# A change to a kernel

A Trainium2 kernel in raw Bass. Each change is traced through the code before it is run; then its result is given, and at the end why.

## The inputs

From the reference program:

~~~python
kernel_name = 'mk_rec_standalone_d1_rec_r8_3b5bcd'
_drawn_inputs = setup_inputs
def setup_inputs(seed: int=0):
    np.random.seed(seed)
    _w = jnp.asarray
    def _rec_inputs():
        import jax
        import jax.numpy as jnp
        _rk = jax.random.key(seed)
        r_user_indices = jax.random.randint(jax.random.fold_in(_rk, 1), (2048,), 0, 1000, jnp.int32)
        return r_user_indices
    r_user_indices = _rec_inputs()
    def _L0_rec_setup():
        import jax, jax.numpy as jnp
        import numpy as np
        U, I, D, L, NNZ = (1000, 2000, 64, 2, 96000)
        N = U + I
        key = jax.random.key(seed)
        ks = jax.random.split(key, 10)
        return {'user_indices': jnp.arange(U, dtype=jnp.int64) if jax.config.jax_enable_x64 else jnp.arange(U, dtype=jnp.int32), 'item_indices': jnp.arange(I, dtype=jnp.int32), 'adj_rows': jax.random.randint(ks[0], (NNZ,), 0, N, dtype=jnp.int32), 'adj_cols': jax.random.randint(ks[1], (NNZ,), 0, N, dtype=jnp.int32), 'adj_vals': jax.random.uniform(ks[2], (NNZ,), dtype=jnp.float32), 'user_emb': 0.1 * jax.random.normal(ks[3], (U, D), dtype=jnp.float32), 'item_emb': 0.1 * jax.random.normal(ks[4], (I, D), dtype=jnp.float32), 'gc_W': 0.05 * jax.random.normal(ks[5], (L, D, D), dtype=jnp.float32), 'gc_b': jnp.zeros((L, D), dtype=jnp.float32), 'bi_W': 0.05 * jax.random.normal(ks[6], (L, D, D), dtype=jnp.float32), 'bi_b': jnp.zeros((L, D), dtype=jnp.float32)}
    _L0_rec_all = _L0_rec_setup()
    _L0_rec_in = {k: v for k, v in _L0_rec_all.items() if k in ('item_indices', 'adj_rows', 'adj_cols', 'adj_vals', 'user_emb', 'item_emb', 'gc_W', 'gc_b', 'bi_W', 'bi_b')}
    del _L0_rec_all
    return {'r_user_indices': r_user_indices, 'L0_rec_item_indices': _L0_rec_in['item_indices'], 'L0_rec_adj_rows': _L0_rec_in['adj_rows'], 'L0_rec_adj_cols': _L0_rec_in['adj_cols'], 'L0_rec_adj_vals': _L0_rec_in['adj_vals'], 'L0_rec_user_emb': _L0_rec_in['user_emb'], 'L0_rec_item_emb': _L0_rec_in['item_emb'], 'L0_rec_gc_W': _L0_rec_in['gc_W'], 'L0_rec_gc_b': _L0_rec_in['gc_b'], 'L0_rec_bi_W': _L0_rec_in['bi_W'], 'L0_rec_bi_b': _L0_rec_in['bi_b']}
def setup_inputs(seed=0):
    import zlib
    import numpy as np
    out = dict(_drawn_inputs(seed))
    spreads = {'L0_rec_gc_b': (0.0, 0.1), 'L0_rec_bi_b': (0.0, 0.1)}
    factors = {}
    for name, (base, spread) in spreads.items():
        noise = np.random.default_rng([zlib.crc32(name.encode()), seed]).standard_normal(out[name].shape)
        drawn = base * np.exp(spread * noise) if base else spread * noise
        out[name] = jnp.asarray(drawn.astype(out[name].dtype))
    for name, factor in factors.items():
        out[name] = (out[name] * factor).astype(out[name].dtype)
    return out
~~~

## The kernel

This version passes the check below. Parts that the changes do not touch are left out, as marked.

~~~python
from contextlib import ExitStack
import concourse.bass as bass
from concourse import mybir
ALU = mybir.AluOpType
ACT = mybir.ActivationFunctionType
AX = mybir.AxisListType
F32 = mybir.dt.float32
BF16 = mybir.dt.bfloat16
I32 = mybir.dt.int32
U32 = mybir.dt.uint32
I16 = mybir.dt.int16
P = 128
BANK = 512
BATCH = 16
ROUND = 12582912.0
BIG = 8193.0
CB = 125
RB = 60
CHUNK = 500
def build(nc, user_idx, item_idx, adj_rows, adj_cols, adj_vals, user_emb, item_emb,
          gc_W, gc_b, bi_W, bi_b, out):
    NU, NI = user_idx.shape[0], item_idx.shape[0]
    D = user_emb.shape[1]
    L = gc_W.shape[0]
    N = NU + NI
    GRAPH = user_emb.shape[0] + item_emb.shape[0]
    UT = NU // P
    IT = -(-NI // P)
    GT = UT + IT
    LAST = NI - (IT - 1) * P
    NT = -(-N // CB)
    NCOL = NT * CB
    ET = adj_rows.shape[0] // P
    NB1 = GRAPH // CB
    NB2 = GRAPH // RB
    NBATCH = -(-ET // BATCH)
    EP = NBATCH * BATCH
    THIRDS = -(-NBATCH // BATCH)
    SLOTS = THIRDS * BATCH
    GW = 8
    NG = -(-NB2 // GW)
    GROUPS = [(a, min(GW, NB2 - a)) for a in range(0, NB2, GW)]
    THIRD_OF = [min(g // 2, THIRDS - 1) for g in range(NG)]
    SPAN = [(16 * h, (16 if h < THIRDS - 1 else NB2 - 16 * h)) for h in range(THIRDS)]
    PAIRS3 = (NB2 - 16 * (THIRDS - 1)) // 2
    F1 = 5
    F2 = F1 - 1
    PLACE = 64
    SQ = GRAPH // CHUNK
    HALF_BANK = GW
    LATE = 3
    HELD = 4
    SPILLED = NB1 - 2 - HELD
    CH = [(a, min(CHUNK, NCOL - a)) for a in range(0, NCOL, CHUNK)]
    NCH = len(CH)
    Q = 4
    QC = NI // Q
    HQ = Q // 2
    TG = 4
    NTG = GT // TG
    NMG = -(-NT // GW)
    OB = 8
    assert 2 * D == P and L == 2 and GRAPH == NB1 * CB == NB2 * RB and N <= OB * BANK
    assert NBATCH % 2 == 1 and NB1 % 2 == 0 and SLOTS > NBATCH and SPILLED % 2 == 0
    with ExitStack() as ctx:
        def sb(name, shape, dt=F32):
            return ctx.enter_context(nc.sbuf_tensor(name, shape, dt))
        def sem(name):
            return ctx.enter_context(nc.semaphore(name))
        class Arena:
            def __init__(self, name, words):
                self.mem, self.at, self.words = sb(name, [P, words]), 0, words
            def take(self, shape, dt=F32):
                n = 1
                for s in shape:
                    n *= s
                w = n if dt in (F32, I32) else -(-n // 2)
                v = self.mem[:, self.at:self.at + w]
                self.at += w
                assert self.at <= self.words, (self.at, self.words)
                if dt != F32:
                    v = v.bitcast(dt)[:, 0:n]
                names = "abcdefg"[:len(shape)]
                if len(shape) > 1:
                    v = v.rearrange(f"p ({' '.join(names)}) -> p {' '.join(names)}", **dict(zip(names, shape)))
                return v
            def reuse(self):
                self.at = 0
        ps = ctx.enter_context(nc.psum_tensor("ps", [P, 8, BANK], F32))
        spill = nc.dram_tensor("spilled_blocks", [SPILLED, P, GRAPH], F32, kind="Internal").ap()
        table = nc.dram_tensor("ego_table", [NCOL, D], F32, kind="Internal").ap()
# ... lines 92 to 99 left out
        ones = sb("ones", [P, P], BF16)
        count = sb("count", [P, P], BF16)
        zeros = sb("zeros", [P, BANK], BF16)
        iota_s = sb("iota_s", [P, P + 1, 2], I16)
        iota_1 = sb("iota_1", [P, P, 2], I16)
        iota_b = sb("iota_b", [P, NB2 + 1, 2], BF16)
        mask_1 = sb("mask_1", [P, NB1, BATCH], BF16)
        mask_2 = sb("mask_2", [P, NB2, SLOTS], BF16)
        rows_i = sb("rows_i", [P, ET], I32)
        cols_i = sb("cols_i", [P, ET], I32)
        vals = sb("vals", [P, ET])
        rank1 = sb("rank1", [P, EP], I16)
        rank2 = sb("rank2", [P, NB1, SLOTS], I16)
        rk = sb("rk", [P, 2, BATCH])
# ... lines 114 to 118 left out
        below = sb("below", [P, 1])
        work = sb("work", [P, 2, GRAPH])
# ... lines 121 to 134 left out
        HB = BATCH // 2
        work_mem = Arena("work_mem", 18870)
        slots1 = work_mem.take([NB1, F1, SLOTS], BF16)
        onehot_slot = work_mem.take([2, HB, P, 2], BF16)
        spread2 = work_mem.take([2, NB2 * F2, BATCH], BF16)
        spread1 = spread2[:, :, 0:NB1 * F1, :]
        bins2 = work_mem.take([2, NB2, SLOTS], BF16)
        scan2 = work_mem.take([NB2, SLOTS], BF16)
        slots2 = work_mem.take([2, F2, NB2], BF16)
        place_c = work_mem.take([NB2], I16)
        place_r = work_mem.take([NB2], I16)
        onehot_c = work_mem.take([2, PAIRS3, P, 2], BF16)
        onehot_r = work_mem.take([RB, 2 * PAIRS3], BF16)
        valued = work_mem.take([2, RB, 3, 2 * PAIRS3], BF16)
        matched = work_mem.take([2, BATCH, NB2], BF16)
        bins1 = bins2.rearrange("p a b c -> p (a b c)")[:, 0:2 * NB1 * BATCH].rearrange("p (a b c) -> p a b c", a=2, b=NB1)
        scan1 = scan2.rearrange("p b c -> p (b c)")[:, 0:2 * NB1 * BATCH].rearrange("p (a b c) -> p a b c", a=2, b=NB1)
        work_mem.reuse()
        stack = work_mem.take([NCOL])
        emb2 = work_mem.take([NCOL])
        late = work_mem.take([LATE, GRAPH])
        zb = sb("zb", [P, 2, CHUNK])
        lk = sb("lk", [P, 2, BANK])
        s_iota = zb[:, :, :].rearrange("p a b -> p (a b)")[:, 0:BANK]
        res = work
        junk = held_mem.mem[:, 0:NI // 2].bitcast(BF16)
        names = """idx_loaded w_loaded edges_loaded consts_ready zeroed pool_ready gathered prep_done
            l1_bins rank_rounded l1_rank l1_rank_read l1_slots l1_scattered l1_stored
            tr_ready tr_copied nm_ready nm_copied pads_zeroed
            l2_bins l2_rank l2_rank_read l2_slots l2_scattered l2_stored
            l3_places l3_onehot l3_ready l3_built l3_stored lhs_ready side_zeroed side_added
            flag_parts flag_vec flag_sum flag_ready table_written
            s_counted s_staged s_gathered s_scaled s_onehot s_summed s_side
            stack_zeroed side_ready stack_ready z_ready zb_ready lk_ready e_ready e_copied emb1_copied
            nm2_ready nm2_copied score_ready max_parts max_ready exp_ready ln_ready shift_ready
            left_ready right_ready""".split()
        S = {n: sem(n) for n in names}
        stored_out = [sem("stored_out0"), sem("stored_out1")]
        block_saved = [sem("block_saved0"), sem("block_saved1")]
        NSLOT = 2 + HELD + LATE
        block_back = [sem(f"block_back{i}") for i in range(NSLOT)]
        ORDER = [NB1 - 2, NB1 - 1] + list(range(SPILLED, NB1 - 2)) + list(range(SPILLED))
        NRES = 2 + HELD
        def ring(i):
            s = i % NSLOT
            if s < 2:
                return work[:, s, :]
            if s < NRES:
                return held[:, s - 2, :]
            return late[:, s - NRES, :]
        def side_piece(q):
            return ps[(q % 2) * D:(q % 2) * D + D, q // 2, 0:CHUNK]
        def at(x, k=1):
            return bass.ds(x, k)
        block = ctx.enter_context(nc.Block())
        @block.sync
        def _(sp):
            with nc.allow_non_contiguous_dma("small loads across partitions"):
                sp.dma_start(cols_i[:, :], adj_cols.rearrange("(p t) -> p t", p=P)).then_inc(S["edges_loaded"], 16)
# ... lines 194 to 204 left out
            with sp.Fori(0, (SPILLED) // 2) as pair:
                k = 2 * pair
                for j in range(2):
                    sp.wait_ge(S["l3_stored"], k * NG + NG * (j + 1))
                    sp.dma_start(spill[at(k + j), :, :].rearrange("a p c -> p (a c)"), work[:, j, :]).then_inc(block_saved[j], 16)
            for k in range(SPILLED, NB1 - 2):
                sp.wait_ge(S["l3_stored"], NG * (k + 1))
                sp.dma_start(held[:, k - SPILLED, :], work[:, k % 2, :]).then_inc(block_saved[k % 2], 16)
            def bring_back(i):
                if i >= NRES and i < NSLOT:
                    sp.wait_ge(S["l3_built"], NB1 * NG)
                if i >= NSLOT:
                    sp.wait_ge(S["side_added"], NB1 + 1 + i - NSLOT)
                sp.dma_start(ring(i), spill[ORDER[i]]).then_inc(block_back[i % NSLOT], 16)
# ... lines 219 to 222 left out
            def fallback(l):
                sp.wait_ge(S["nm_copied"], NMG)
                if l:
                    sp.wait_ge(S["nm2_copied"], NCH)
                sp.dma_start(table.rearrange("(t p) d -> p t d", p=CB), ego_nm[0:CB, :, :]).then_inc(S["table_written"], 16)
# ... lines 228 to 242 left out
        def _(pool):
            ready = S["consts_ready"]
            nc.gpsimd.memset(ones[:, :], 1.0)
            nc.gpsimd.memset(count[:, :], -1.0)
            nc.gpsimd.memset(ident[:, :], 0.0)
            nc.gpsimd.memset(fold[:, :], 0.0)
            nc.gpsimd.memset(s_zero[:, :], 0)
            nc.gpsimd.memset(zeros[:, :], 0.0)
            nc.gpsimd.memset(one_f[:, :], 1.0)
            nc.gpsimd.memset(below[:, :], 1.0 - BIG)
            nc.gpsimd.memset(mask_1[:, :, :], 1.0)
            nc.gpsimd.memset(wblk[:, :, :], 0.0).then_inc(S["zeroed"], 1)
            pool.wait_ge(S["zeroed"], 1)
            nc.gpsimd.memset(mask_1[:, :, 0:1], 0.0)
            nc.gpsimd.affine_select(out=count[:, :], in_=count[:, :], compare_op=ALU.is_ge, fill=0.0,
                                    base=0, pattern=[[-1, P]], channel_multiplier=1)
# ... lines 259 to 261 left out
                           allow_small_or_imprecise_dtypes=True)
            nc.gpsimd.iota(iota_s[:, :, :], pattern=[[1, P + 1], [0, 2]], base=0, channel_multiplier=0,
                           allow_small_or_imprecise_dtypes=True).then_inc(ready, 1)
            pool.wait_ge(ready, 1)
            nc.gpsimd.affine_select(out=count[:, :], in_=count[:, :], compare_op=ALU.not_equal, fill=BIG - 1,
                                    base=0, pattern=[[-1, P]], channel_multiplier=1).then_inc(ready, 1)
            nc.gpsimd.memset(mask_2[:, :, :], 1.0)
            nc.gpsimd.affine_select(out=ident[:, :], in_=ident[:, :], compare_op=ALU.not_equal, fill=1.0,
                                    base=0, pattern=[[-1, P]], channel_multiplier=1)
            nc.gpsimd.affine_select(out=fold[:, :], in_=fold[:, :], compare_op=ALU.not_equal, fill=1.0,
                                    base=0, pattern=[[-1, D]], channel_multiplier=1).then_inc(ready, 1)
            pool.wait_ge(ready, 3)
            nc.gpsimd.memset(mask_2[:, :, 0:1], 0.0)
            nc.gpsimd.affine_select(out=fold[:, :], in_=fold[:, :], compare_op=ALU.not_equal, fill=1.0,
                                    base=-D, pattern=[[-1, D]], channel_multiplier=1).then_inc(ready, 1)
            pool.wait_ge(S["idx_loaded"], 48)
            for t in range(GT):
                n = LAST if t == GT - 1 else P
                src = user_emb if t < UT else item_emb
# ... lines 281 to 283 left out
            def hand_over(k, j):
                nc.gpsimd.tensor_copy(lhs[0:CB, j, :], ego_nm[0:CB, at(k), :].rearrange("p a d -> p (a d)")).then_inc(S["lhs_ready"], 1)
            pool.wait_ge(S["nm_copied"], NMG)
            hand_over(0, 0)
            hand_over(1, 1)
            with pool.Fori(1, (NB1) // 2) as pair:
                k = 2 * pair
                for j in range(2):
                    pool.wait_ge(S["side_added"], k + (j - 1))
                    hand_over(k + j, j)
            def fallback(l):
                if l:
                    pool.wait_ge(S["lk_ready"], l * NCH)
                nc.gpsimd.iota(s_iota, pattern=[[1, BANK]], base=0, channel_multiplier=0,
                               allow_small_or_imprecise_dtypes=True).then_inc(S["s_counted"], 1)
# ... lines 299 to 312 left out
        def _(pe):
            mm = nc.tensor.matmul
            def rank1_of(m, j):
                pe.wait_ge(S["l1_bins"], 2 * m + 2)
                flat = lambda x: x.rearrange("p b c -> p (b c)")
                if isinstance(m, int):
                    if m >= 2:
                        pe.wait_ge(S["l1_rank_read"], m - 1)
                else:
                    pe.wait_ge(S["l1_rank_read"], m - 1)
                mm(ps[:, 4 + j, 0:NB1 * BATCH], ones[:, :], flat(scan1[:, j]), start=True, stop=False)
                mm(ps[:, 4 + j, 0:NB1 * BATCH], count[:, :], flat(bins1[:, j]), start=False, stop=True).then_inc(S["l1_rank"], 1)
            def scatter1(m, j, first=False):
                pe.wait_ge(S["l1_slots"], m + 1)
                if not first:
                    pe.wait_ge(S["l1_stored"], m - 1)
                for t in range(BATCH):
                    x = mm(ps[:, 6 + j, 0:NB1 * F1], onehot_slot[:, j, t // 2, :, t % 2], spread1[:, j, :, t], start=(t == 0), stop=(t == BATCH - 1))
                x.then_inc(S["l1_scattered"], 1)
            pe.wait_ge(S["consts_ready"], 2)
            rank1_of(0, 0)
            rank1_of(1, 1)
# ... lines 335 to 338 left out
                m = 2 * pair
                rank1_of(m + 1, 1)
                scatter1(m, 0)
                rank1_of(m + 2, 0)
                scatter1(m + 1, 1)
            scatter1(NBATCH - 1, 0)
            pe.wait_ge(S["consts_ready"], 4)
            pe.wait_ge(S["gathered"], 16 * GT)
            pe.wait_ge(S["l1_stored"], NBATCH)
            pe.wait_ge(S["l1_rank_read"], NBATCH)
            for g in range(NTG):
                for i in range(TG):
                    t = g * TG + i
# ... lines 352 to 359 left out
            for g in range(NMG):
                for i in range(min(GW, NT - g * GW)):
                    a = (g * GW + i) * CB
                    x = nc.tensor.transpose(ps[0:CB, g, i * D:(i + 1) * D], emb01[0:D, a:a + CB], ident[0:D, 0:D])
                x.then_inc(S["nm_ready"], 1)
            pe.wait_ge(S["nm_copied"], NMG)
            def rank2_of(c, j, h, first=False):
                if h == 0:
                    pe.wait_ge(S["l2_bins"], 2 * c + 2)
                if not (first and h == 0):
                    pe.wait_ge(S["l2_rank_read"], THIRDS * c + h)
                for b in range(BATCH // HALF_BANK):
                    s = slice(h * BATCH + b * HALF_BANK, h * BATCH + (b + 1) * HALF_BANK)
                    o = ps[:, 4 + b, 0:NB2 * HALF_BANK].rearrange("p (b c) -> p b c", b=NB2)
                    mm(o, ones[:, :], scan2[:, :, s], start=True, stop=False)
                    x = mm(o, count[:, :], bins2[:, j, :, s], start=False, stop=True)
                x.then_inc(S["l2_rank"], 1)
            def scatter2(c, j, h, first=False):
                pe.wait_ge(S["l2_slots"], THIRDS * c + (h + 1))
                if h == 0 and not first:
                    pe.wait_ge(S["l2_stored"], c)
                w = (j + h) % 2
                for t in range(BATCH):
                    x = mm(ps[:, 3, 0:NB2 * F2], onehot_slot[:, w, t // 2, :, t % 2], spread2[:, w, :, t],
                           start=(h == 0 and t == 0), stop=(h == THIRDS - 1 and t == BATCH - 1))
                x.then_inc(S["l2_scattered"], 1)
            def level3(k, j, g, early):
                a, n = GROUPS[g]
                w = (j + g) % 2
                h = THIRD_OF[g]
                u = (j + h) % 2
                pe.wait_ge(S["l3_ready"], k * THIRDS + (h + 1))
                if not (early and g < 2):
                    pe.wait_ge(S["l3_stored"], k * NG + (g - 1))
                for b in range(n):
                    i = a + b - SPAN[h][0]
                    for v in range(3):
                        x = mm(ps[:, 6 + w, b * RB:(b + 1) * RB], onehot_c[:, u, i // 2, :, i % 2], valued[:, u, :, v, i],
                               start=(v == 0), stop=(v == 2))
                x.then_inc(S["l3_built"], 1)
            def add_side(k, j):
                pe.wait_ge(S["l3_stored"], (k + 1) * NG)
                pe.wait_ge(S["lhs_ready"], k + 1)
                for q in range(SQ):
                    x = mm(side_piece(q), lhs[0:CB, j, :], work[0:CB, j, q * CHUNK:(q + 1) * CHUNK],
                           start=False, stop=True, skip_group_check=True)
                x.then_inc(S["side_added"], 1)
            def step(c, j, l2=True, l3=True, add=True, first=False):
                if l2:
                    rank2_of(c, j, 0, first)
                if add:
                    add_side(c - 2, j)
                for h in range(THIRDS):
                    if l2 and h + 1 < THIRDS:
                        rank2_of(c, j, h + 1, first)
                    if l3:
                        for g in range(NG):
                            if THIRD_OF[g] == h:
                                level3(c - 1, 1 - j, g, isinstance(c, int) and c == 1)
                    if l2:
                        scatter2(c, j, h, first)
            for q in range(SQ):
                mm(side_piece(q), zeros[:, 0:D], zeros[:, 0:CHUNK], start=True, stop=True)
            step(0, 0, l3=False, add=False, first=True)
            step(1, 1, add=False)
            with pe.Fori(1, (NB1) // 2) as pair:
                c = 2 * pair
                step(c, 0)
                step(c + 1, 1)
            step(NB1, 0, l2=False)
            pe.wait_ge(S["flag_vec"], 1)
            pe.wait_ge(S["l2_rank_read"], NB1 * THIRDS)
            mm(ps[0:1, 4, 0:1], over[:, 2:3], one_f[:, :], start=True, stop=True).then_inc(S["flag_sum"], 1)
            step(NB1 + 1, 1, l2=False, l3=False)
            pe.wait_ge(S["flag_ready"], 1)
            overflow = pe.value_load(flag[0:1, 0:1])
            def fallback(l):
                pe.wait_ge(S["side_ready"], (l + 1) * SQ)
                def add_tile(t, first):
                    for b in range(OB):
                        pe.wait_ge(S["s_onehot"], t * OB + (l * ET * OB + b + 1))
                        if b == 0:
                            pe.wait_ge(S["s_scaled"], t + (l * ET + 1))
                        mm(ps[0:D, b, :], s_gv[:, :], lk[:, b % 2, :], start=first, stop=True,
                           skip_group_check=True).then_inc(S["s_summed"], 1)
                add_tile(0, True)
                with pe.Fori(1, ET) as t:
# ... lines 447 to 465 left out
                def z_of(k):
                    a, w = CH[k]
                    n = l * NCH + k
                    pe.wait_ge(S["stack_ready"], n + 1)
                    if n >= 2:
                        pe.wait_ge(S["zb_ready"], n - 1)
                    mm(ps[:, 4 + k % 2, 0:w], wT[:, l, :], stack[:, a:a + w], start=True, stop=True).then_inc(S["z_ready"], 1)
# ... lines 473 to 502 left out
        def _(dve):
            v = nc.vector
            done = [0]
            def chain(ins):
                done[0] += 1
                ins.then_inc(S["prep_done"], 1)
                dve.wait_ge(S["prep_done"], done[0])
# ... lines 510 to 531 left out
            def batch(m, k=1):
                return bass.ds(m * BATCH, k * BATCH)
            def along(x, shape, axis):
                return x.unsqueeze(axis).to_broadcast(shape)
            def paired(x):
                return x.rearrange("p (t c) -> p t c", c=2) if len(x.shape) == 2 else x.rearrange("p b (t c) -> p b t c", c=2)
            def bins_of(m, j):
                o = [P, NB1, HB, 2]
                v.tensor_tensor(paired(bins1[:, j]), along(iota_b[:, 0:NB1, :], o, 2), along(paired(cbin[:, batch(m)]), o, 1), ALU.is_equal).then_inc(S["l1_bins"], 1)
            def scan_of(m, j):
                dve.wait_ge(S["l1_bins"], 2 * m + 1)
                v.tensor_tensor_scan(scan1[:, j].rearrange("p b c -> p (b c)"), mask_1[:, :, :].rearrange("p b c -> p (b c)"),
                                     bins1[:, j].rearrange("p b c -> p (b c)"), 0.0, ALU.mult, ALU.add).then_inc(S["l1_bins"], 1)
            def read_rank(m, j):
                dve.wait_ge(S["l1_rank"], m + 1)
                v.tensor_reduce(rank1[:, batch(m)], ps[:, 4 + j, 0:NB1 * BATCH].rearrange("p (b c) -> p c b", c=BATCH),
                                AX.X, ALU.max).then_inc(S["l1_rank_read"], 1)
            def batch_step(m, j, first=False, last=False):
                read_rank(m, j)
                if not last:
                    bins_of(m + 1, 1 - j)
                if not first:
                    dve.wait_ge(S["l1_scattered"], m - 1)
                times_fields(spread1[:, j], bins1[:, j], NB1, pay[:, :, batch(m)], F1)
                if not last:
                    scan_of(m + 1, 1 - j)
                dve.wait_ge(S["l1_rank_read"], m + 1)
                slot_onehot(j, rank1[:, batch(m)], iota_1[:, :, :]).then_inc(S["l1_slots"], 1)
            def slot_onehot(w, rank, iota):
                o = [P, HB, P, 2]
                return v.tensor_tensor(onehot_slot[:, w], along(iota, o, 1), along(paired(rank), o, 2), ALU.is_equal)
            def times_fields(out, bins, nb, fields, nf):
                o = [P, nb, nf, BATCH]
                v.tensor_tensor(out.rearrange("p (b f) c -> p b f c", f=nf), along(bins, o, 2), along(fields, o, 1), ALU.mult)
# ... lines 566 to 568 left out
            batch_step(1, 1, first=True)
            with dve.Fori(1, (NBATCH - 1) // 2) as pair:
                m = 2 * pair
                batch_step(m, 0)
                batch_step(m + 1, 1)
            batch_step(NBATCH - 1, 0, last=True)
            dve.wait_ge(S["consts_ready"], 4)
            dve.wait_ge(S["l1_stored"], NBATCH)
            dve.wait_ge(S["l1_scattered"], NBATCH)
            def col_bin(c, f):
                return slots1[:, bass.ds(c, 1), f, :].rearrange("p a c -> p (a c)")
            def bins2_of(c, j):
                v.tensor_tensor(paired(bins2[:, j]), along(iota_b[:, 1:NB2 + 1, :], [P, NB2, SLOTS // 2, 2], 2),
                                along(paired(col_bin(c, 0)), [P, NB2, SLOTS // 2, 2], 1), ALU.is_equal).then_inc(S["l2_bins"], 1)
                dve.wait_ge(S["l2_bins"], 2 * c + 1)
                v.tensor_tensor_scan(scan2.rearrange("p b c -> p (b c)"), mask_2[:, :, :].rearrange("p b c -> p (b c)"),
                                     bins2[:, j].rearrange("p b c -> p (b c)"), 0.0, ALU.mult, ALU.add).then_inc(S["l2_bins"], 1)
            def spread_of(c, j, h, first):
                w = (j + h) % 2
                if not (first and h < 2):
                    dve.wait_ge(S["l2_scattered"], c * THIRDS + (h - 1))
                s = slice(h * BATCH, (h + 1) * BATCH)
                fields = slots1[:, bass.ds(c, 1), 1:F1, s].rearrange("p a f c -> p (a f) c")
                times_fields(spread2[:, w], bins2[:, j, :, s], NB2, fields, F2)
            def slots2_of(c, j, h):
                w = (j + h) % 2
                dve.wait_ge(S["l2_rank_read"], c * THIRDS + (h + 1))
                r = rank2[:, bass.ds(c, 1), h * BATCH:(h + 1) * BATCH].rearrange("p a c -> p (a c)")
                v.tensor_copy(r, rk[:, w, :]).then_inc(S["rank_rounded"], 1)
                dve.wait_ge(S["rank_rounded"], c * THIRDS + (h + 1))
                slot_onehot(w, r, iota_s[:, 1:P + 1, :]).then_inc(S["l2_slots"], 1)
            def places_of(k, j):
                dve.wait_ge(S["l2_stored"], k + 1)
                bits = slots2[:, j, 0, :].bitcast(I16)
                v.tensor_scalar(place_c, bits, P - 1, None, ALU.bitwise_and)
                v.tensor_scalar(place_r, bits, 7, None, ALU.logical_shift_right).then_inc(S["l3_places"], 1)
            def level3(k, j, h, early):
                a, n = SPAN[h]
                u = (j + h) % 2
                if h == 0:
                    places_of(k, j)
                if not (early and h < 2):
                    dve.wait_ge(S["l3_built"], k * NG + (4 - NG, 0, 2)[h])
                s, t = slice(a, a + n), slice(0, n // 2)
                if h == 0:
                    dve.wait_ge(S["l3_places"], k + 1)
                if not (early and h == 0):
                    dve.wait_ge(S["l3_ready"], k * THIRDS + h)
                v.tensor_tensor(paired(onehot_r[:, :, 0:n]), along(iota_s[:, PLACE:PLACE + RB, :], [P, RB, n // 2, 2], 2),
                                along(paired(place_r[:, s]), [P, RB, n // 2, 2], 1), ALU.is_equal).then_inc(S["l3_onehot"], 1)
                v.tensor_tensor(onehot_c[:, u, t], along(iota_s[:, 0:P, :], [P, n // 2, P, 2], 1),
                                along(paired(place_c[:, s]), [P, n // 2, P, 2], 2), ALU.is_equal)
                dve.wait_ge(S["l3_onehot"], k * THIRDS + (h + 1))
                o = [P, RB, 3, n]
                v.tensor_tensor(valued[:, u, :, :, 0:n], along(onehot_r[:, :, 0:n], o, 2),
                                along(slots2[:, j, 1:F2, s], o, 1), ALU.mult).then_inc(S["l3_ready"], 1)
            def step(c, j, l2=True, l3=True, first=False, early=False, more=True):
                if l2:
                    spread_of(c, j, 0, first)
                for h in range(THIRDS):
                    if l3:
                        level3(c - 1, 1 - j, h, early)
                    if l2:
                        if h + 1 < THIRDS:
                            spread_of(c, j, h + 1, first)
                        slots2_of(c, j, h)
                if l2 and more:
                    bins2_of(c + 1, 1 - j)
            bins2_of(0, 0)
            step(0, 0, l3=False, first=True)
            step(1, 1, early=True)
            with dve.Fori(1, (NB1 - 2) // 2) as pair:
                c = 2 * pair
                step(c, 0)
# ... lines 643 to 650 left out
            dve.wait_ge(parts, 1)
            v.tensor_scalar(worst[:, 0:1], worst[:, 0:1], 1.0 - BIG, None, ALU.add).then_inc(parts, 1)
            dve.wait_ge(parts, 2)
            v.tensor_tensor(over[:, 0:1], worst[:, 0:1], worst[:, 1:2], ALU.max)
            v.tensor_tensor(over[:, 1:2], worst[:, 2:3], worst[:, 3:4], ALU.max).then_inc(parts, 1)
            dve.wait_ge(parts, 3)
            v.tensor_scalar(over[:, 0:1], over[:, 0:1], P + 0.5, None, ALU.is_gt)
            v.tensor_scalar(over[:, 1:2], over[:, 1:2], GRAPH - 0.5, None, ALU.is_gt).then_inc(parts, 1)
            dve.wait_ge(parts, 4)
            v.tensor_tensor(over[:, 2:3], over[:, 0:1], over[:, 1:2], ALU.add).then_inc(S["flag_vec"], 1)
# ... lines 661 to 666 left out
                def stage(t):
                    v.tensor_copy(s_col[:, :], cols_i[:, bass.ds(t, 1)])
                    v.tensor_copy(s_rv[:, 0:1], rows_i[:, bass.ds(t, 1)])
                    v.tensor_copy(s_rv[:, 1:2], vals[:, bass.ds(t, 1)]).then_inc(S["s_staged"], 1)
                def products(t, first):
                    n = t + (l * ET + 1)
                    dve.wait_ge(S["s_staged"], n)
                    dve.wait_ge(S["s_gathered"], n * 16)
                    v.tensor_scalar(s_gv[:, :], s_g[:, :], s_rv[:, 1:2], None, ALU.mult).then_inc(S["s_scaled"], 1)
                    for b in range(OB):
                        if not (first and b < 2):
                            dve.wait_ge(S["s_summed"], t * OB + (l * ET * OB + b - 1))
                        v.tensor_scalar(lk[:, b % 2, :], s_iota, s_rv[:, 0:1], -float(b * BANK), ALU.subtract, ALU.is_equal).then_inc(S["s_onehot"], 1)
                    dve.wait_ge(S["s_summed"], t * OB + (l * ET * OB + OB))
# ... lines 681 to 702 left out
                def mult(k):
                    a, w = CH[k]
                    v.tensor_tensor(stack[D:P, a:a + w], ego[0:D, a:a + w], stack[0:D, a:a + w], ALU.mult).then_inc(S["stack_ready"], 1)
                def leaky(k):
                    n = l * NCH + k
                    w = CH[k][1]
                    dve.wait_ge(S["zb_ready"], n + 1)
                    if k >= 2:
                        dve.wait_ge(S["e_ready" if l else "nm2_ready"], n - 1)
                    v.scalar_tensor_tensor(out=lk[:, k % 2, 0:w], in0=zb[:, k % 2, 0:w], scalar=0.01, in1=zb[:, k % 2, 0:w],
                                           op0=ALU.mult, op1=ALU.max).then_inc(S["lk_ready"], 1)
                def to_node_order(k):
                    a, w = CH[k]
                    dve.wait_ge(S["nm2_ready"], k + 1)
                    v.tensor_copy(ego_nm[0:CB, a // CB:(a + w) // CB, :],
                                  ps[0:CB, 2 + k % 2, 0:w // CB * D].rearrange("p (t d) -> p t d", d=D)).then_inc(S["nm2_copied"], 1)
# ... lines 719 to 728 left out
            def bank_half(ut, h):
                return ps[:, ut % 2 * Q + h * HQ:ut % 2 * Q + (h + 1) * HQ, 0:QC]
# ... lines 731 to 746 left out
        def _(act):
            def copy(o, i):
                return nc.scalar.activation(o, i, ACT.Copy)
            nc.scalar.preload_act_table_set("natural_log_exp_and_others")
            act.wait_ge(S["pads_zeroed"], 1)
            def store1(m, j):
                act.wait_ge(S["l1_scattered"], m + 1)
                copy(slots1[:, :, :, bass.ds(m, 1)].rearrange("p b f a -> p (b f a)"), ps[:, 6 + j, 0:NB1 * F1]).then_inc(S["l1_stored"], 1)
            with act.Fori(0, (NBATCH - 1) // 2) as pair:
                m = 2 * pair
# ... lines 757 to 759 left out
            for g in range(NTG):
                act.wait_ge(S["tr_ready"], g + 1)
                w = min(TG * P, N - g * TG * P)
                copy(emb01[0:D, g * TG * P:g * TG * P + w], ps[0:D, g, 0:w]).then_inc(S["tr_copied"], 1)
            for l in range(L):
                act.wait_ge(S["tr_ready"], NTG + l + 1)
                copy(wT[:, l, :], ps[:, l, 0:P]).then_inc(S["tr_copied"], 1)
            for g in range(NMG):
                act.wait_ge(S["nm_ready"], g + 1)
                n = min(GW, NT - g * GW)
                copy(ego_nm[0:CB, g * GW:g * GW + n, :], ps[0:CB, g, 0:n * D].rearrange("p (t d) -> p t d", d=D)).then_inc(S["nm_copied"], 1)
            def store3(k, j, g, early):
                a, n = GROUPS[g]
                act.wait_ge(S["l3_built"], k * NG + (g + 1))
                if g == 0 and not early:
                    act.wait_ge(S["side_added"], k - 1)
                    act.wait_ge(block_saved[j], (k - j) * 8)
                copy(work[:, j, a * RB:(a + n) * RB], ps[:, 6 + (j + g) % 2, 0:n * RB]).then_inc(S["l3_stored"], 1)
            def store2(c, j, early):
                act.wait_ge(S["l2_scattered"], c * THIRDS + THIRDS)
                if not early:
                    act.wait_ge(S["l3_ready"], (c - 1) * THIRDS)
                copy(slots2[:, j], ps[:, 3, 0:NB2 * F2].rearrange("p (b f) -> p f b", f=F2)).then_inc(S["l2_stored"], 1)
            def read_ranks(c, j, h, first=False):
                w = (j + h) % 2
                act.wait_ge(S["l2_rank"], c * THIRDS + (h + 1))
                if not (first and h < 2):
                    act.wait_ge(S["rank_rounded"], c * THIRDS + (h - 1))
                    act.wait_ge(S["l2_rank_read"], c * THIRDS + (h - 1))
                for t in range(BATCH):
                    b, i = t // HALF_BANK, t % HALF_BANK
                    x = nc.scalar.activation(matched[:, w, t, :], ps[:, 4 + b, 0:NB2 * HALF_BANK].rearrange("p (b c) -> p b c", c=HALF_BANK)[:, :, i],
                                             ACT.Relu, bias=below[:, :], accum_out=rk[:, w, t:t + 1])
                x.then_inc(S["l2_rank_read"], 1)
            def step(c, j, l2=True, l3=True, early3=False, early2=False, first=False):
                if l2:
                    read_ranks(c, j, 0, first)
                for h in range(THIRDS):
                    if l2 and h + 1 < THIRDS:
                        read_ranks(c, j, h + 1, first)
                    if l3:
                        for g in range(NG):
                            if THIRD_OF[g] == h:
                                store3(c - 1, 1 - j, g, early3)
                if l2:
                    store2(c, j, early2)
            act.wait_ge(S["consts_ready"], 4)
            step(0, 0, l3=False, early2=True, first=True)
            step(1, 1, early3=True, early2=True)
            step(2, 0, early3=True)
            step(3, 1)
            with act.Fori(2, (NB1) // 2) as pair:
                c = 2 * pair
                step(c, 0)
                step(c + 1, 1)
            step(NB1, 0, l2=False)
            for l in range(L):
                act.wait_ge(S["side_added"], NB1 * (l + 1))
                if l:
                    act.wait_ge(S["z_ready"], l * NCH)
                for q in range(1, SQ, 2):
                    copy(stack[0:D, q * CHUNK:(q + 1) * CHUNK], side_piece(q)).then_inc(S["side_ready"], 1)
                def add_bias(k):
                    n = l * NCH + k
                    w = CH[k][1]
                    act.wait_ge(S["z_ready"], n + 1)
                    if n >= 2:
                        act.wait_ge(S["lk_ready"], n - 1)
                    nc.scalar.activation(zb[:, k % 2, 0:w], ps[:, 4 + k % 2, 0:w], ACT.Identity, bias=bias[:, l:l + 1]).then_inc(S["zb_ready"], 1)
                add_bias(0)
                add_bias(1)
                for k, (a, w) in enumerate(CH):
                    act.wait_ge(S["e_ready"], l * NCH + k + 1)
                    new = emb2[0:D, a:a + w] if l else emb01[D:P, a:a + w]
                    copy(new, ps[0:D, 6 + k % 2, 0:w]).then_inc(S["e_copied"], 1)
                    if k + 2 < NCH:
                        add_bias(k + 2)
                if l == 0:
                    act.wait_ge(S["e_copied"], NCH)
                    copy(emb2[0:D, :], emb01[D:P, :]).then_inc(S["emb1_copied"], 1)
            act.wait_ge(S["z_ready"], L * NCH)
# ... lines 841 to 855 left out
_INS = ["r_user_indices", "L0_rec_item_indices", "L0_rec_adj_rows", "L0_rec_adj_cols", "L0_rec_adj_vals",
        "L0_rec_user_emb", "L0_rec_item_emb", "L0_rec_gc_W", "L0_rec_gc_b", "L0_rec_bi_W", "L0_rec_bi_b"]
def kernel(**inputs):
# ... lines 859 to 863 left out
    for name in _INS:
        a = np.ascontiguousarray(inputs[name])
        arrays[f"in_{name}"] = a
        args.append(nc.dram_tensor(f"in_{name}", a.shape, mybir.dt.from_np(a.dtype), kind="ExternalInput").ap())
    shape = (inputs["r_user_indices"].shape[0], inputs["L0_rec_item_indices"].shape[0])
    args.append(nc.dram_tensor("out_scores", shape, F32, kind="ExternalOutput").ap())
# ... lines 870 to 873 left out
~~~

## The check

Each version is built for the chip and then run in the instruction-level simulator with its race detector on. The run must end, and the outputs must be finite and agree with the reference within bounds. A version can fail by a data race, a semaphore race, a deadlock, NaN or inf, wrong values, a read of memory that it has not written, or a refusal by the build. The simulator fills memory that was never written with NaN and refuses most reads of bytes that still belong to an earlier tile.

## Change 1, to the kernel above

~~~diff
--- before.py
+++ after.py
@@ -47,6 +47,7 @@
     F2 = F1 - 1
     PLACE = 64
     SQ = GRAPH // CHUNK
+    COUNTS = (GRAPH // RB) * GW
     HALF_BANK = GW
     LATE = 3
     HELD = 4
@@ -104,7 +105,10 @@
         iota_1 = sb("iota_1", [P, P, 2], I16)
         iota_b = sb("iota_b", [P, NB2 + 1, 2], BF16)
         mask_1 = sb("mask_1", [P, NB1, BATCH], BF16)
-        mask_2 = sb("mask_2", [P, NB2, SLOTS], BF16)
+        earlier = sb("earlier", [P, P], BF16)
+        before = sb("before", [P, SLOTS], BF16)
+        select = sb("select", [P, 2 * SLOTS - 1], BF16)
+        tile_count = sb("tile_count", [P, NB2], BF16)
         rows_i = sb("rows_i", [P, ET], I32)
         cols_i = sb("cols_i", [P, ET], I32)
         vals = sb("vals", [P, ET])
@@ -139,7 +143,6 @@
         spread2 = work_mem.take([2, NB2 * F2, BATCH], BF16)
         spread1 = spread2[:, :, 0:NB1 * F1, :]
         bins2 = work_mem.take([2, NB2, SLOTS], BF16)
-        scan2 = work_mem.take([NB2, SLOTS], BF16)
         slots2 = work_mem.take([2, F2, NB2], BF16)
         place_c = work_mem.take([NB2], I16)
         place_r = work_mem.take([NB2], I16)
@@ -148,7 +151,7 @@
         valued = work_mem.take([2, RB, 3, 2 * PAIRS3], BF16)
         matched = work_mem.take([2, BATCH, NB2], BF16)
         bins1 = bins2.rearrange("p a b c -> p (a b c)")[:, 0:2 * NB1 * BATCH].rearrange("p (a b c) -> p a b c", a=2, b=NB1)
-        scan1 = scan2.rearrange("p b c -> p (b c)")[:, 0:2 * NB1 * BATCH].rearrange("p (a b c) -> p a b c", a=2, b=NB1)
+        scan1 = work_mem.take([2, NB1, BATCH], BF16)
         work_mem.reuse()
         stack = work_mem.take([NCOL])
         emb2 = work_mem.take([NCOL])
@@ -161,7 +164,7 @@
         names = """idx_loaded w_loaded edges_loaded consts_ready zeroed pool_ready gathered prep_done
             l1_bins rank_rounded l1_rank l1_rank_read l1_slots l1_scattered l1_stored
             tr_ready tr_copied nm_ready nm_copied pads_zeroed
-            l2_bins l2_rank l2_rank_read l2_slots l2_scattered l2_stored
+            l2_bins l2_counted l2_count_read l2_rank l2_rank_read l2_slots l2_scattered l2_stored
             l3_places l3_onehot l3_ready l3_built l3_stored lhs_ready side_zeroed side_added
             flag_parts flag_vec flag_sum flag_ready table_written
             s_counted s_staged s_gathered s_scaled s_onehot s_summed s_side
@@ -265,13 +268,22 @@
             pool.wait_ge(ready, 1)
             nc.gpsimd.affine_select(out=count[:, :], in_=count[:, :], compare_op=ALU.not_equal, fill=BIG - 1,
                                     base=0, pattern=[[-1, P]], channel_multiplier=1).then_inc(ready, 1)
-            nc.gpsimd.memset(mask_2[:, :, :], 1.0)
+            nc.gpsimd.memset(earlier[:, :], 1.0)
+            nc.gpsimd.memset(before[:, :], 1.0)
+            nc.gpsimd.memset(select[:, :], 0.0)
             nc.gpsimd.affine_select(out=ident[:, :], in_=ident[:, :], compare_op=ALU.not_equal, fill=1.0,
                                     base=0, pattern=[[-1, P]], channel_multiplier=1)
             nc.gpsimd.affine_select(out=fold[:, :], in_=fold[:, :], compare_op=ALU.not_equal, fill=1.0,
                                     base=0, pattern=[[-1, D]], channel_multiplier=1).then_inc(ready, 1)
             pool.wait_ge(ready, 3)
-            nc.gpsimd.memset(mask_2[:, :, 0:1], 0.0)
+            nc.gpsimd.memset(select[:, SLOTS - 1:SLOTS], 1.0)
+            nc.gpsimd.affine_select(out=earlier[:, :], in_=earlier[:, :], compare_op=ALU.is_gt, fill=0.0,
+                                    base=0, pattern=[[1, P]], channel_multiplier=-1)
+            nc.gpsimd.affine_select(out=before[:, :], in_=before[:, :], compare_op=ALU.is_gt, fill=0.0,
+                                    base=0, pattern=[[1, SLOTS]], channel_multiplier=-1).then_inc(ready, 1)
+            pool.wait_ge(ready, 4)
+            nc.gpsimd.affine_select(out=earlier[:, :], in_=earlier[:, :], compare_op=ALU.not_equal, fill=BIG,
+                                    base=0, pattern=[[-1, P]], channel_multiplier=1)
             nc.gpsimd.affine_select(out=fold[:, :], in_=fold[:, :], compare_op=ALU.not_equal, fill=1.0,
                                     base=-D, pattern=[[-1, D]], channel_multiplier=1).then_inc(ready, 1)
             pool.wait_ge(S["idx_loaded"], 48)
@@ -342,7 +354,7 @@
                 rank1_of(m + 2, 0)
                 scatter1(m + 1, 1)
             scatter1(NBATCH - 1, 0)
-            pe.wait_ge(S["consts_ready"], 4)
+            pe.wait_ge(S["consts_ready"], 5)
             pe.wait_ge(S["gathered"], 16 * GT)
             pe.wait_ge(S["l1_stored"], NBATCH)
             pe.wait_ge(S["l1_rank_read"], NBATCH)
@@ -363,16 +375,26 @@
                     x = nc.tensor.transpose(ps[0:CB, g, i * D:(i + 1) * D], emb01[0:D, a:a + CB], ident[0:D, 0:D])
                 x.then_inc(S["nm_ready"], 1)
             pe.wait_ge(S["nm_copied"], NMG)
+            def count2_of(c, j, first=False):
+                pe.wait_ge(S["l2_bins"], c + 1)
+                if not first:
+                    pe.wait_ge(S["l2_count_read"], c)
+                for t in range(SLOTS):
+                    x = mm(ps[0:SLOTS, 4, COUNTS:COUNTS + NB2], select[:, SLOTS - 1 - t:2 * SLOTS - 1 - t], bins2[:, j, :, t],
+                           start=(t == 0), stop=(t == SLOTS - 1))
+                x.then_inc(S["l2_counted"], 1)
             def rank2_of(c, j, h, first=False):
                 if h == 0:
-                    pe.wait_ge(S["l2_bins"], 2 * c + 2)
+                    pe.wait_ge(S["l2_count_read"], c + 1)
                 if not (first and h == 0):
                     pe.wait_ge(S["l2_rank_read"], THIRDS * c + h)
                 for b in range(BATCH // HALF_BANK):
-                    s = slice(h * BATCH + b * HALF_BANK, h * BATCH + (b + 1) * HALF_BANK)
+                    a = h * BATCH + b * HALF_BANK
                     o = ps[:, 4 + b, 0:NB2 * HALF_BANK].rearrange("p (b c) -> p b c", b=NB2)
-                    mm(o, ones[:, :], scan2[:, :, s], start=True, stop=False)
-                    x = mm(o, count[:, :], bins2[:, j, :, s], start=False, stop=True)
+                    mm(o, earlier[:, :], bins2[:, j, :, a:a + HALF_BANK], start=True, stop=True)
+                    for i in range(HALF_BANK):
+                        x = mm(o[:, :, i], before[0:SLOTS, a + i:a + i + 1].to_broadcast([SLOTS, P]), tile_count[0:SLOTS, :],
+                               start=False, stop=True, skip_group_check=True)
                 x.then_inc(S["l2_rank"], 1)
             def scatter2(c, j, h, first=False):
                 pe.wait_ge(S["l2_slots"], THIRDS * c + (h + 1))
@@ -404,7 +426,7 @@
                     x = mm(side_piece(q), lhs[0:CB, j, :], work[0:CB, j, q * CHUNK:(q + 1) * CHUNK],
                            start=False, stop=True, skip_group_check=True)
                 x.then_inc(S["side_added"], 1)
-            def step(c, j, l2=True, l3=True, add=True, first=False):
+            def step(c, j, l2=True, l3=True, add=True, first=False, more=True):
                 if l2:
                     rank2_of(c, j, 0, first)
                 if add:
@@ -412,20 +434,25 @@
                 for h in range(THIRDS):
                     if l2 and h + 1 < THIRDS:
                         rank2_of(c, j, h + 1, first)
+                    if l2 and more and h == THIRDS - 1:
+                        count2_of(c + 1, 1 - j)
                     if l3:
                         for g in range(NG):
                             if THIRD_OF[g] == h:
                                 level3(c - 1, 1 - j, g, isinstance(c, int) and c == 1)
                     if l2:
                         scatter2(c, j, h, first)
+            count2_of(0, 0, first=True)
             for q in range(SQ):
                 mm(side_piece(q), zeros[:, 0:D], zeros[:, 0:CHUNK], start=True, stop=True)
             step(0, 0, l3=False, add=False, first=True)
             step(1, 1, add=False)
-            with pe.Fori(1, (NB1) // 2) as pair:
+            with pe.Fori(1, (NB1 - 2) // 2) as pair:
                 c = 2 * pair
                 step(c, 0)
                 step(c + 1, 1)
+            step(NB1 - 2, 0)
+            step(NB1 - 1, 1, more=False)
             step(NB1, 0, l2=False)
             pe.wait_ge(S["flag_vec"], 1)
             pe.wait_ge(S["l2_rank_read"], NB1 * THIRDS)
@@ -572,7 +599,7 @@
                 batch_step(m, 0)
                 batch_step(m + 1, 1)
             batch_step(NBATCH - 1, 0, last=True)
-            dve.wait_ge(S["consts_ready"], 4)
+            dve.wait_ge(S["consts_ready"], 5)
             dve.wait_ge(S["l1_stored"], NBATCH)
             dve.wait_ge(S["l1_scattered"], NBATCH)
             def col_bin(c, f):
@@ -580,13 +607,12 @@
             def bins2_of(c, j):
                 v.tensor_tensor(paired(bins2[:, j]), along(iota_b[:, 1:NB2 + 1, :], [P, NB2, SLOTS // 2, 2], 2),
                                 along(paired(col_bin(c, 0)), [P, NB2, SLOTS // 2, 2], 1), ALU.is_equal).then_inc(S["l2_bins"], 1)
-                dve.wait_ge(S["l2_bins"], 2 * c + 1)
-                v.tensor_tensor_scan(scan2.rearrange("p b c -> p (b c)"), mask_2[:, :, :].rearrange("p b c -> p (b c)"),
-                                     bins2[:, j].rearrange("p b c -> p (b c)"), 0.0, ALU.mult, ALU.add).then_inc(S["l2_bins"], 1)
             def spread_of(c, j, h, first):
                 w = (j + h) % 2
                 if not (first and h < 2):
                     dve.wait_ge(S["l2_scattered"], c * THIRDS + (h - 1))
+                if h == 0:
+                    dve.wait_ge(S["l2_bins"], c + 1)
                 s = slice(h * BATCH, (h + 1) * BATCH)
                 fields = slots1[:, bass.ds(c, 1), 1:F1, s].rearrange("p a f c -> p (a f) c")
                 times_fields(spread2[:, w], bins2[:, j, :, s], NB2, fields, F2)
@@ -626,14 +652,14 @@
                 if l2:
                     spread_of(c, j, 0, first)
                 for h in range(THIRDS):
+                    if l2 and more and h == THIRDS - 1:
+                        bins2_of(c + 1, 1 - j)
                     if l3:
                         level3(c - 1, 1 - j, h, early)
                     if l2:
                         if h + 1 < THIRDS:
                             spread_of(c, j, h + 1, first)
                         slots2_of(c, j, h)
-                if l2 and more:
-                    bins2_of(c + 1, 1 - j)
             bins2_of(0, 0)
             step(0, 0, l3=False, first=True)
             step(1, 1, early=True)
@@ -791,27 +817,35 @@
                     x = nc.scalar.activation(matched[:, w, t, :], ps[:, 4 + b, 0:NB2 * HALF_BANK].rearrange("p (b c) -> p b c", c=HALF_BANK)[:, :, i],
                                              ACT.Relu, bias=below[:, :], accum_out=rk[:, w, t:t + 1])
                 x.then_inc(S["l2_rank_read"], 1)
-            def step(c, j, l2=True, l3=True, early3=False, early2=False, first=False):
+            def read_counts(c):
+                act.wait_ge(S["l2_counted"], c + 1)
+                copy(tile_count[0:SLOTS, :], ps[0:SLOTS, 4, COUNTS:COUNTS + NB2]).then_inc(S["l2_count_read"], 1)
+            def step(c, j, l2=True, l3=True, early3=False, early2=False, first=False, more=True):
                 if l2:
                     read_ranks(c, j, 0, first)
                 for h in range(THIRDS):
                     if l2 and h + 1 < THIRDS:
                         read_ranks(c, j, h + 1, first)
+                    if l2 and more and h == THIRDS - 1:
+                        read_counts(c + 1)
                     if l3:
                         for g in range(NG):
                             if THIRD_OF[g] == h:
                                 store3(c - 1, 1 - j, g, early3)
                 if l2:
                     store2(c, j, early2)
-            act.wait_ge(S["consts_ready"], 4)
+            act.wait_ge(S["consts_ready"], 5)
+            read_counts(0)
             step(0, 0, l3=False, early2=True, first=True)
             step(1, 1, early3=True, early2=True)
             step(2, 0, early3=True)
             step(3, 1)
-            with act.Fori(2, (NB1) // 2) as pair:
+            with act.Fori(2, (NB1 - 2) // 2) as pair:
                 c = 2 * pair
                 step(c, 0)
                 step(c + 1, 1)
+            step(NB1 - 2, 0)
+            step(NB1 - 1, 1, more=False)
             step(NB1, 0, l2=False)
             for l in range(L):
                 act.wait_ge(S["side_added"], NB1 * (l + 1))
~~~

### Trace

1. The diff, in order.
- Constants: `COUNTS = (GRAPH // RB) * GW`, a column offset.
- SBUF: `mask_2` goes; `earlier`, `before`, `select` and `tile_count` arrive, all BF16.
- Arena: `scan2` goes; `scan1` gets its own [2, NB1, BATCH].
- Semaphores: `l2_counted`, `l2_count_read` added.
- Pool: constants built, `consts_ready` now reaches 5.
- PE: wait of 5; new `count2_of` into bank 4; `rank2_of` rebuilt on banks 4 and 5; `step` gains `more`; the loop ends two steps earlier, which are then written out.
- DVE: wait of 5; the scan goes; `l2_bins` counts 1 per block; `bins2_of` moves to h = 2.
- ACT: `read_counts`, wait of 5, loop peeled.

2. Sizes. GRAPH = 3000, NB1 = 24, NB2 = 50, ET = 750, NBATCH = 47, THIRDS = 3, SLOTS = 48, GW = HALF_BANK = 8, NG = 7. COUNTS = 400, so counts lie in columns 400 to 449 of bank 4, inside its 512. Ranks use columns 0 to 399. The takes from the arena lose 50*48/2 = 1200 words and gain 2*24*16/2 = 384, so they still fit its fixed 18870. `mask_2` freed 4800 bytes per partition; the new constants need 642 before padding. Space closes.

3. Pool constants. Does `consts_ready` reach 5 in order? The increments are the iota (1), `count` (2), first `fold` (3), `before` (4), second `fold` (5). The waits of 3 and 4 stand before the selects that reread `earlier` and `fold`. PE, DVE and ACT now wait for 5 before level 2. All four new constants are written before use; `tile_count` rows 0 to 47 are written by `read_counts(0)` before `rank2_of(0, 0)`, which waits for `l2_count_read >= 1`. This closes.

4. Counting matmuls. `select[:, SLOTS - 1 - t:2 * SLOTS - 1 - t]` puts its 1 at output column t: index 47 minus start 47 - t. For t = 0 the slice is 47:95, for t = 47 it is 0:48; width is 95. Each matmul adds the count of slot t to row t of [48, 50] and zeros elsewhere. Only t = 0 has `start=True`. Counts are at most 128, exact in BF16. Operands are SBUF BF16 and the output is PSUM fp32, so they are legal.

5. Rank matmuls. `earlier` covers 400 columns with `start=True`, setting the bits; eight matmuls then add `before[0:SLOTS, a+i]` times `tile_count` at stride 8. `before[p, s]` is 1 for p < s, so each adds the earlier slots' count. The accumulation closes: the Trainium skill's PSUM page says a matmul without `first_mm` adds where the bit is set, and here all are set. The start clears the bits of the count columns too, but not their data, and those are finished.

6. Is the diagonal right? Before, `count` had `fill=BIG - 1` = 8192, and the inclusive scan supplied the own 1. An own entry gave 8193 + r for zero-based rank r. Now `fill=BIG` = 8193 goes into `earlier`, which is BF16. With 8 significant bits the spacing at 8192 is 64, so 8193 is stored as 8192. An own entry gives 8192 + r. ACT adds `below` = 1 - 8193 = -8192, leaving r where r + 1 was. `slot_onehot(w, r, iota_s[:, 1:P + 1, :])` compares with 1 to 128. So r = 0 matches nothing and every other edge moves down one place. One edge per nonempty (block, bin) is lost, up to 24*50 = 1200 of 96000. This is a real value fault on every schedule; the size at the scores depends on bounds not printed.

7. DVE order. `bins2_of(c + 1, 1 - j)` runs at h = 2 after `slots2_of(c, 1)`. Does it overwrite `bins2[1 - j]` of block c - 1 too early? `slots2_of(c, 1)` waited for `l2_rank_read >= 3c + 2`, so PE has passed block c - 1's rank matmuls; its spreads were earlier DVE work, completed before the `l2_scattered` values already awaited. PE `count2_of(c)` also precedes `rank2_of(c)`. This closes. `spread_of(c, j, 0)` waits `l2_bins >= c + 1`, matching one increment per block; some DVE loop tail lines are left out.

8. Deadlock. PE at h = 2 needs `l2_bins >= c + 2`; DVE reaches it after rank read h = 1 and after `spread_of(c, j, 2)`, which waits for `l2_scattered >= 3c + 1`, given by PE at h = 0; of other engines, `level3` for h = 1 waits only for `l3_built >= 7k`. ACT reaches `read_counts(c + 1)` after `read_ranks(c, 2)`, whose matmuls precede `count2_of`. No cycle. With `more=False` at c = 23, both PE and ACT make 24 count passes: one initial and one for each of c = 0 to 22. `tile_count` is overwritten only after `l2_rank >= 3c + 3`, so its readers are done.

9. Bank 4, the new sharing. Who orders `count2_of(c + 1, 1 - j)` against the reads of `rank2_of(c, j, 2)`? PE issues rank h = 2, then `count2_of`, whose waits are `l2_bins >= c + 2` and `l2_count_read >= c + 1`. For c = 0 these are 2 and 1. `l2_count_read` = 1 comes from `read_counts(0)`, before any rank read. `l2_bins` = 2 comes from `bins2_of(1, 1)`, behind `slots2_of(0, 1)`, which waits only for `l2_rank_read >= 2`, the read of h = 1. Nothing waits for `l2_rank_read >= 3`, which is the read of h = 2.

10. At that time ACT runs `read_ranks(0, 0, 2)`: for t = 0 to 7, `ps[:, 4, ...]` over all 128 partitions. PE writes `ps[0:SLOTS, 4, COUNTS:COUNTS + NB2]`, partitions 0 to 47. The bytes differ, yet bank 4 and quadrants 0 and 1 are shared. The PSUM page says two engines in one bank and quadrant collide even on disjoint columns, reads included. The overlap is also likely in time: 8 bank-4 activations at roughly 0.3 µs span over 2 µs, and DVE needs only a one-hot and a bins pass first. For a middle block c = 10 the waits are 12 and 11, with 33 rank reads still pending: the same gap. The last count pass (c = 22) has it too.

11. Other reads of bank 4. `read_counts` waits for `l2_counted`, and `rank2_of(c + 1, 0)` waits for `l2_count_read >= c + 2`; those are ordered. The flag matmul waits for all 72 rank reads.

12. Weighing. Two faults stand: a PE write into bank 4 unordered with ACT's reads of that bank, at c = 0 already, and a rank one too small from 8193 in BF16. The second is certain but shows only in the final comparison; the first arises during the run and the check counts bank conflicts as races. The forecast is a race, with wrong values as the second candidate.

Verdict before the run: it fails with a data race (chance of passing: 4 in 100).

### Result

The version failed with a data race.

~~~text
PsumBankConflict: PSUM bank conflict (core 0): PE WRITE(ps) and the earlier Activation READ(ps) both use PSUM bank 4, partitions 0-31, and nothing orders them: the earlier instruction is Activation instruction #103 and engine PE is only synchronized with Activation instructions through #95.
Prior Instruction I-4410 : ACT Activation out=[dt.bfloat16@work_mem_set+34074:[[37740, 128], [1, 50]], dt.float32@rk_set+7:[[32, 128], [1, 1]]] in=[dt.float32@ps_set+2055:[[4096, 128], [8, 50]], dt.float32@below_set:[[1, 128], [1, 1]], 1, 0] func=ActivationFunctionType.Relu 
Current Instruction I-776 :  PE Matmult wait:S[l2_count_read]>=1 out=[dt.float32@ps_set+2448:[[4096, 48], [1, 50]]] in=[dt.bfloat16@work_mem_set+18656:[[37740, 128], [48, 50]], dt.bfloat16@select_set+47:[[95, 128], [1, 48]]] start_tensor_calc=True stop_tensor_calc=False tile_size=(128, 64) tile_position=(0, 0) 
~~~

## Trying a fix

Steps 9 and 10 found it: I-776, `count2_of(1, 1)` at t = 0 with `l2_count_read` >= 1, writes bank 4 while I-4410, #103, is the t = 7 read of `read_ranks(0, 0, 2)`; PE knows only #95. Step 6's diagonal and bias are mended too.

~~~diff
--- before.py
+++ after.py
@@ -253,5 +253,5 @@
             nc.gpsimd.memset(zeros[:, :], 0.0)
             nc.gpsimd.memset(one_f[:, :], 1.0)
-            nc.gpsimd.memset(below[:, :], 1.0 - BIG)
+            nc.gpsimd.memset(below[:, :], 2.0 - BIG)
             nc.gpsimd.memset(mask_1[:, :, :], 1.0)
             nc.gpsimd.memset(wblk[:, :, :], 0.0).then_inc(S["zeroed"], 1)
@@ -283,5 +283,5 @@
                                     base=0, pattern=[[1, SLOTS]], channel_multiplier=-1).then_inc(ready, 1)
             pool.wait_ge(ready, 4)
-            nc.gpsimd.affine_select(out=earlier[:, :], in_=earlier[:, :], compare_op=ALU.not_equal, fill=BIG,
+            nc.gpsimd.affine_select(out=earlier[:, :], in_=earlier[:, :], compare_op=ALU.not_equal, fill=BIG - 1,
                                     base=0, pattern=[[-1, P]], channel_multiplier=1)
             nc.gpsimd.affine_select(out=fold[:, :], in_=fold[:, :], compare_op=ALU.not_equal, fill=1.0,
@@ -380,4 +380,5 @@
                 if not first:
                     pe.wait_ge(S["l2_count_read"], c)
+                    pe.wait_ge(S["l2_rank_read"], THIRDS * c)
                 for t in range(SLOTS):
                     x = mm(ps[0:SLOTS, 4, COUNTS:COUNTS + NB2], select[:, SLOTS - 1 - t:2 * SLOTS - 1 - t], bins2[:, j, :, t],
~~~

The added wait counts every rank read through the previous block, so no count pass can meet them in bank 4. ACT issues `read_ranks(c, 2)` before `read_counts(c + 1)`, and its operands need no later PE work, so no cycle appears. An own entry gives 8192 + r, and bias -8191 leaves r + 1; other bins and pads stay at 0. A left-out use of `below` or an unseen DVE tail remains the risk; a pass is likely. Chance of passing: 87 in 100.

The patched version passed the check.

The run confirms that both edits together pass; neither was tested alone, and the patched version was not run on a chip. The new `l2_rank_read` wait cures the bank fault: it orders each count pass after the previous block's last rank reads. It gives up the overlap of `count2_of(c + 1)` with those reads, and the PE work queued behind waits too. The change's counting scheme stays whole.

## Why change 1 failed

The deciding rule is from the Trainium skill's PSUM page: two engines may not use one PSUM bank and quadrant at once, even on disjoint columns. Before the change, bank 4 was rewritten in level 2 only by `rank2_of`, whose `l2_rank_read` wait covered every earlier read. The second rule is BF16's 8 significant bits: from 8192 up only multiples of 64 are held. Overlapping accesses would harm a chip: the page reports `PSUM_COLLISION` and wrong data for readers.

The trace in hindsight. The forecast was right. Steps 9 and 10 decided it, naming the pair of accesses and the bank that the message prints.

Step 10, "with 33 rank reads still pending", is false: at c = 10 PE is ordered after 32 rank reads, and one, the 33rd, is pending.

Step 10, "span over 2 µs", is not supported by the ScalarE page: 8 × about 322 ns less 7 × 93 ns is about 1.9 µs, and the page gives no time for the accumulator output. "likely in time" rested on that estimate, and the message shows missing order, not overlap. Its "DVE needs only a one-hot and a bins pass first" also leaves out the rounding copy in `slots2_of` and PE's own `scatter2(0, 0, 1)`, both of which stand before `count2_of(1, 1)`.

Step 6's second fault, 8193 stored as 8192 in BF16, was not run by itself. The patched version lacks it: `fill=BIG - 1` with `below` at `2.0 - BIG` gives 8192 + r - 8191 = r + 1.

Step 7 notes DVE loop lines left out; the tail after the DVE loop is among them, so the order of its last blocks rests on lines not printed and on the pass.

To carry over. When a change puts a new matmul output into spare columns of a PSUM bank, list every other engine's reads and writes of that bank in the quadrants that the output touches, and find the waits that order each of them before or after the new write; disjoint columns do not protect.
